# A change to a kernel

A Trainium2 kernel in raw Bass. Each change is traced through the code before it is run; then its result is given, and at the end why.

## The inputs

From the reference program:

~~~python
kernel_name = 'mk_gnn_resnorm_d1_gnn_r16_bf87d7'
_drawn_inputs = setup_inputs
def setup_inputs(seed: int=0):
    np.random.seed(seed)
    _w = jnp.asarray
    def _rec_inputs():
        import jax
        import jax.numpy as jnp
        _gk = jax.random.key(seed)
        x = 0.0002542 + 0.9999 * jax.random.normal(jax.random.fold_in(_gk, 1), (6250, 128), jnp.float32)
        src = jax.random.randint(jax.random.fold_in(_gk, 2), (100000,), 0, 6250, jnp.int32)
        dst = jnp.minimum((6250 * jax.random.uniform(jax.random.fold_in(_gk, 3), (100000,)) ** 2.0).astype(jnp.int32), 99999)
        _o = jnp.argsort(dst, stable=True)
        src = src[_o]
        dst = dst[_o]
        edge_type_4 = jax.random.randint(jax.random.fold_in(_gk, 12), (100000,), 0, 4, jnp.int32)
        return (x, src, dst, edge_type_4)
    x, src, dst, edge_type_4 = _rec_inputs()
    def _L0_gnn_setup():
        import jax, jax.numpy as jnp
        import numpy as np
        N_NODES = 6250
        N_EDGES = 40000
        D = 128
        N_REL = 4
        N_LAYERS = 3
        def _rgcn_conv(x, edge_index, edge_type, W, root, bias):
            src, dst = (edge_index[0], edge_index[1])
            x_src = x[src]
            out = x @ root + bias
            for r in range(N_REL):
                mask = (edge_type == r).astype(x.dtype)
                s = jax.ops.segment_sum(x_src * mask[:, None], dst, num_segments=N_NODES)
                c = jax.ops.segment_sum(mask, dst, num_segments=N_NODES)
                mean = s / jnp.maximum(c, 1.0)[:, None]
                out = out + mean @ W[r]
            return out
        key = jax.random.key(seed)
        k = jax.random.split(key, 6)
        edge_index = jax.random.randint(k[0], (2, N_EDGES), 0, N_NODES, dtype=jnp.int32)
        edge_type = jax.random.randint(k[1], (N_EDGES,), 0, N_REL, dtype=jnp.int32)
        x_init = jax.random.normal(k[2], (N_NODES, D), dtype=jnp.float32)
        scale = 1.0 / np.sqrt(D)
        weights = jax.random.normal(k[3], (N_LAYERS, N_REL, D, D), dtype=jnp.float32) * scale
        roots = jax.random.normal(k[4], (N_LAYERS, D, D), dtype=jnp.float32) * scale
        biases = jax.random.normal(k[5], (N_LAYERS, D), dtype=jnp.float32) * 0.01
        return {'edge_index': edge_index, 'edge_type': edge_type, 'x_init': x_init, 'weights': weights, 'roots': roots, 'biases': biases}
    _L0_gnn_all = _L0_gnn_setup()
    _L0_gnn_in = {k: v for k, v in _L0_gnn_all.items() if k in ('weights', 'roots', 'biases')}
    del _L0_gnn_all
    return {'x': x, 'src': src, 'dst': dst, 'edge_type_4': edge_type_4, 'L0_gnn_weights': _L0_gnn_in['weights'], 'L0_gnn_roots': _L0_gnn_in['roots'], 'L0_gnn_biases': _L0_gnn_in['biases']}
def setup_inputs(seed=0):
    import zlib
    import numpy as np
    out = dict(_drawn_inputs(seed))
    spreads = {}
    factors = {'L0_gnn_biases': 7.639}
    for name, (base, spread) in spreads.items():
        noise = np.random.default_rng([zlib.crc32(name.encode()), seed]).standard_normal(out[name].shape)
        drawn = base * np.exp(spread * noise) if base else spread * noise
        out[name] = jnp.asarray(drawn.astype(out[name].dtype))
    for name, factor in factors.items():
        out[name] = (out[name] * factor).astype(out[name].dtype)
    return out
~~~

## The kernel

This version passes the check below. Parts that the changes do not touch are left out, as marked.

~~~python
import math
import numpy as np
import concourse.bass as bass
import concourse.mybir as mybir
from contextlib import ExitStack
F32 = mybir.dt.float32
I32 = mybir.dt.int32
U8 = mybir.dt.uint8
BF16 = mybir.dt.bfloat16
F16 = mybir.dt.float16
F32R = mybir.dt.float32r
ALU = mybir.AluOpType
ACT = mybir.ActivationFunctionType
AX = mybir.AxisListType
P = 128
D = 128
NR = 4
NL = 3
RW = 1024
FAR = 1000000
EPS = 1e-5
# ... lines 22 to 30 stand in the diff
        self.N, self.E = N, E
        self.NP = NP = -(-E // RW)
        self.NG = NG = -(-E // 512)
        self.NT = -(-E // P)
        self.NB = NB = -(-N // P)
        node = lambda g: N * (g / NG) ** 2
        self.need = [max(0, int((node(g) - 96) // P)) for g in range(2 * NP)]
        self.win = []
# ... lines 39 to 50 left out
        for _, _, c in self.win:
# ... lines 52 to 54 left out
        self.W = [min(w, len(self.win)) for w in WINDOWS]
# ... lines 56 to 59 left out
        for w, g in zip(self.W, self.G1):
            last = self.win[w - 1][0]
            k = min(NB, max(int(node(last) + 40) // P + 2, int(node(g) + 40) // P + 1))
            self.most[last] = min(self.most[last], P * (k - 1))
            if g < NG:
# ... lines 65 to 70 stand in the diff
                self.phases.append(cur)
                cur = []
# ... lines 73 to 78 stand in the diff
    e = np.arange(P, dtype=np.float32)
    return {
# ... lines 81 to 85 left out
        "c_most": pl.most.reshape(pl.NP, 2),
        "c_iota16": np.tile(np.arange(NR * P, dtype=np.float16), (P, 1)),
# ... lines 88 to 94 stand in the diff
        if it[0] == "X":
            return 0.0, 0.7, 0.7
        if it[0] == "P":
# ... lines 98 to 104 stand in the diff
        return {"N": (0.0, 2.0, 0.0), "M": (0.5, 0.0, 0.6), "F": (0.0, 0.7, 0.0), "G": (0.9, 0.6, 0.0)}[it[0]]
    split = []
    for li in range(NL):
        W, KH, sparse = pl.W[li], pl.KH[li], pl.sparse[li]
        NS = len(sparse)
# ... lines 110 to 114 left out
        arrive, eaten, items = [], [], []
        rows = [("X", li, b) for b in reversed(range(NX)) if b not in split]
        if li:
            items += rows
        rows = [b for b in range(-(-KH // 4), NX)] if li < NL - 1 else []
        split = []
        dense = []
        bins = lambda w: [("P", w, g) for g in range(pl.win[w][0], pl.win[w][1])]
        xs = [("X", li, b) for b in range(NX)]
        if 0 in pl.built[li]:
            for n, it in enumerate(bins(0)):
                dense.append(it)
                if n % 2 and xs:
                    dense.append(xs.pop(0))
# ... lines 129 to 142 stand in the diff
            dense.append(("F", w))
        dense.append(("G", W - 1))
        pace = max(1.0, (sum(ntile) * gather - ENDING) / sum(max(cost(li, it)) for it in dense)) if li else 1.0
# ... lines 146 to 151 stand in the diff
                flush()
            items.append(it)
# ... lines 154 to 157 left out
        def flush():
            b = batches.pop(0)
# ... lines 160 to 165 stand in the diff
            if n >= NS or (n >= R and n - R >= len(eaten)):
                return False
# ... lines 168 to 170 left out
        while True:
# ... lines 172 to 175 left out
            if len(eaten) == NS and not dense:
# ... lines 177 to 179 left out
                while batches:
# ... lines 181 to 187 stand in the diff
            if rows and len(dense) < 2 and min(4 * rows[0] + 8, pl.NB) <= done:
                split.append(rows.pop(0))
# ... lines 190 to 213 left out
            elif nx and (free or nx[0] != "G") and (n == NS or nx[0] == "X" or due <= pe):
                dense.pop(0)
                if nx[0] == "G":
# ... lines 217 to 222 stand in the diff
                pe = max(pe + p, dve - 1, act - 1)
            elif n < NS or dense:
# ... lines 225 to 237 left out
def rgcn_kernel(nc, x, src, dst, typ, weights, roots, biases, c_ident, c_iota, c_tri, c_col, c_need,
                c_most, c_iota16, out):
    N, E = x.shape[0], src.shape[0]
    pl = Plan(N, E)
    NP, NG, NT, NB, NSL, TH = pl.NP, pl.NG, pl.NT, pl.NB, pl.NSL, pl.TH
# ... lines 243 to 262 stand in the diff
    sbase = [sum(len(pl.sparse[j]) for j in range(li)) for li in range(NL)]
    wbase = [sum(pl.W[:li]) for li in range(NL)]
# ... lines 265 to 267 left out
    width = [c * NB for _, _, c in pl.win]
    layers = schedule(pl, R)
# ... lines 270 to 276 stand in the diff
    t_of, lasts = {}, []
    for li, items in enumerate(layers):
        for n, it in enumerate(items):
            acc_at[li, n] = acc_total
            if it[0] == "A":
# ... lines 282 to 284 left out
                    acc_of[li, s] = acc_total
# ... lines 286 to 292 stand in the diff
            elif it[0] == "M":
# ... lines 294 to 299 stand in the diff
                t_uses.append(("s_tV", tv))
                lasts.append(it[1])
    def added(li, pos):
        k = layers[li][pos][1]
        if k < pl.KH[li]:
            return acc_at[li, pos]
        last = max([n for n, g in enumerate(pl.sparse[li]) if pl.need[g] <= k])
        return acc_of[li, ("S", last)]
    y_no = {(0, k): k for k in range(NB)}
    for li, items in enumerate(layers):
# ... lines 310 to 320 stand in the diff
    pairs, first_of, of_block, last_of = [], {}, {}, {}
    for li, it in ((li, it) for li, items in enumerate(layers) for it in items):
# ... lines 323 to 329 stand in the diff
    ctx = ExitStack()
    with ctx:
        sb = lambda name, shape, dt=F32: ctx.enter_context(nc.sbuf_tensor(name, shape, dt))
        ps = lambda name, shape: ctx.enter_context(nc.psum_tensor(name, shape, F32))
# ... lines 334 to 338 left out
        NC = -(-(NK + P) // P)
        cnt_dram = nc.dram_tensor("cnt_dram", [NC * P, 1], F32).ap()
        a_dram = [nc.dram_tensor(f"a_dram{w}", [P, NB * NR * P], F16).ap() for w in range(W)]
        ident, iota = sb("ident", [P, P]), sb("iota", [P, P])
# ... lines 343 to 358 left out
        idxc = sb("idxc", [P, NT4], I32)
# ... lines 360 to 363 left out
        B = sb("node", [P, NW])
# ... lines 365 to 371 stand in the diff
        dstc = S[:, 2:4].rearrange("p s i c -> p (s i c)")[:, 0:NT4]
        yst = sb("yst", [P, YS, (NR + 1) * D])
# ... lines 374 to 381 left out
        V = sb("V", [P, max(NR * P + OH + NPB * 4 * PBW, 4 * WB + 5 * TH + 4 * (NP + 2))])
# ... lines 383 to 387 left out
        ms = V[:, 0:NR * P]
        oh = V[:, NR * P:NR * P + OH].bitcast(F16).rearrange("p (v c) -> p v c", v=NO)
        ohs, ohk = oh[:, :, 0:P], oh[:, :, P:(1 + NR) * P]
# ... lines 391 to 395 left out
        mv = sb("mv", [P, 4, 2])
# ... lines 397 to 409 stand in the diff
        a_src, a_typ, a_idx, a_dstf, a_rel = row(0, I32), row(1, I32), row(3), row(4), row(5)
        a_dstx = U[0:NP, 2 * RX:3 * RX].bitcast(I32)
# ... lines 412 to 415 left out
        mine, high, low, a_w = row(5, I32), row(8, I32), row(9, I32), row(6)
# ... lines 417 to 424 stand in the diff
        psY = [ps("psY0", [P, 512]), ps("psY1", [P, 512])]
# ... lines 426 to 431 stand in the diff
                 "s_bd s_oh s_dn s_fd s_fp s_bc s_mb s_xa s_cv tSP tPE tACT tDVE tPOOL gd gp s_xw s_n1").split()
        q = {n: sem(n) for n in names}
        s_ring = [sem(f"s_ring{i}") for i in range(R)]
        s_yd = [sem(f"s_yd{i}") for i in range(YS)]
        s_as = [sem(f"s_as{i}") for i in range(AS)]
        s_z = [sem(f"s_z{i}") for i in range(NZ)]
        s_xs = [sem(f"s_xs{i}") for i in range(XS)]
# ... lines 439 to 445 left out
        def sum_cols(e, li, it):
            bank, j, count = bank_of[li, it]
            if j == 0 and count:
# ... lines 449 to 456 stand in the diff
            e.wait_ge(q["s_yev"], n + 1)
            e.dma_start(Y[li % 2][NR * P * k:NR * (P * k + bw[k]), :].rearrange("(n r) f -> n (r f)", r=NR),
                        yst[0:bw[k], n % YS, 0:NR * D]).then_inc(s_yd[n % YS], 16)
            if li:
                e.wait_ge(q["s_rev"], n + 1)
                e.dma_start(h_dram[li][P * k:P * k + bw[k], :], yst[0:bw[k], n % YS, NR * D:(NR + 1) * D]
                            ).then_inc(s_yd[n % YS], 16)
        def y_stored(e, li):
            for s in range(YS):
                e.wait_ge(s_yd[s], sum(store_inc(n) for n in range(s, (li + 1) * NB, YS)))
        def a_view(w, k):
            ks = pl.chunks[k]
# ... lines 469 to 471 left out
        def load_tail(e, t, ap, s):
            if FULL > EVEN:
                e.dma_start(t[EVEN:FULL, :], ap[EVEN * RW:FULL * RW].rearrange("(p j) -> p j", j=RW)).then_inc(s, 16)
            if REST:
                e.dma_start(t[FULL:FULL + 1, 0:REST], ap[FULL * RW:E].rearrange("(a j) -> a j", a=1)).then_inc(s, 16)
        N_ROW = 16 * (1 + (FULL > EVEN) + (REST > 0))
        rowcol = dst[0:FULL * RW].rearrange("(p j) -> p j", j=RW)
        def sync_engine(e):
# ... lines 480 to 501 left out
            for k in range(NB):
                store_y(e, 0, k)
                if k == NB // 2:
                    e.dma_start(wt[:, 1:3].rearrange("i l r o -> i (l r) o"), weights[1:3].rearrange("l r i o -> i (l r) o")).then_inc(q["s_w1"], 16)
# ... lines 506 to 525 left out
        def node_rows(t, k0, m, rr):
            if rr == P:
# ... lines 528 to 537 stand in the diff
                _, l, b = x_order[n]
                ks = list(range(4 * b, min(4 * b + 4, NB)))
                if n >= XS:
                    e.wait_ge(q["s_xw"], n - XS + 1)
                if l:
                    for y in (y_no[l, k] for k in ks):
                        e.wait_ge(s_yd[y % YS], stored(y))
                for a, c, rr in z_parts(ks):
                    e.dma_start(xst[0:rr, n % XS, a * P:c * P].rearrange("p (k f) -> p k f", f=D),
                                node_rows(h_dram[l], ks[a], c - a, rr)).then_inc(s_xs[n % XS], 16)
            y_stored(e, 0)
# ... lines 549 to 561 stand in the diff
                    if b >= NZ:
                        e.wait_ge(s_z[b % NZ], z_uses[b - NZ][1])
                    for a, c, rr in z_parts(ks):
                        e.dma_start(zx[0:rr, b % NZ, a:c, :], node_rows(x, ks[a], c - a, rr)).then_inc(s_z[b % NZ], 16)
# ... lines 566 to 569 left out
                for it in items:
                    if it[0] == "X":
                        n = x_no[it]
                        if it[1]:
                            x_load(n)
# ... lines 575 to 588 stand in the diff
                        b = zb
                        zb += 1
                        e.wait_ge(q["s_no"], b + 1)
                        for a, c, rr in z_parts(it[1]):
                            e.dma_start(node_rows(out, it[1][a], c - a, rr), zx[0:rr, b % NZ, a:c, :]).then_inc(s_z[b % NZ], 16)
# ... lines 594 to 606 left out
        for n, (_, g) in enumerate(sgroups):
# ... lines 608 to 610 left out
        def gather(e, n):
            li, g = sgroups[n]
            if n >= R:
                e.wait_ge(q["s_pe"], n - R + 1)
            for i, t in enumerate(tiles[g]):
                m = rows_of[t]
                at = (n % R) * 512 + i * P
                e.indirect_dma_start(ring[0:m, at:at + P], None, Y[li % 2],
                                     bass.IndirectOffsetOnAxis(ap=idxc[0:m, t:t + 1], axis=0)
                                     ).then_inc(s_ring[n % R], 16)
# ... lines 621 to 633 left out
        def pool_fast(e):
            for n in range(AHEAD, NN):
# ... lines 636 to 642 stand in the diff
            if li == 0:
# ... lines 644 to 652 stand in the diff
            if li:
                e.transpose(root[0:bw[k], P:P + D], h, ident[:])
            e.matmul(root[:, 0:bw[k]], rt[:, li, :], h, start=True, stop=True).then_inc(q["s_rm"], 1)
# ... lines 656 to 687 left out
        def tensor_engine(e):
            def xt(b):
                if b == 0:
                    e.wait_ge(q["s_c"], 16)
                    e.wait_ge(q["s_x0"], 16)
                if b == nxt0 // 4:
                    e.wait_ge(q["s_x1"], 16 * (1 + (N % P > 0)))
                t_free(e, b)
                for k in range(4 * b, min(4 * b + 4, NB)):
                    o = (k % 4) * P
                    last = e.transpose(psT[b % 2][:, o:o + bw[k]], xn[0:bw[k], k, :], ident[0:bw[k], 0:bw[k]])
                last.then_inc(q["s_st"], 1)
# ... lines 700 to 742 left out
        def pe_fast(e):
# ... lines 744 to 747 left out
            for li, items in enumerate(layers):
                for pos, it in enumerate(items):
                    if it[0] == "S":
# ... lines 751 to 754 left out
                        e.wait_ge(s_ring[n % R], ring_need[n])
                        for i, t in enumerate(tiles[g]):
                            m = rows_of[t]
                            at = (n % R) * 512 + i * P
# ... lines 759 to 767 left out
                    elif it[0] == "M":
                        w = it[1]
                        u = t_of[li, it]
                        if w in pl.built[li]:
# ... lines 772 to 778 stand in the diff
                        f = f_no[li, ("F", it[1])]
                        e.wait_ge(q["s_fd"], f + 1)
# ... lines 781 to 784 left out
                    elif it[0] == "L":
                        e.wait_ge(q["s_acc"], acc_at[li, pos])
# ... lines 787 to 793 stand in the diff
            a, b, _ = pl.win[w]
# ... lines 795 to 800 stand in the diff
                first, end = t == 4 * a, t == 4 * b - 1
# ... lines 802 to 805 left out
            last.then_inc(q["s_pu"], 1)
# ... lines 807 to 828 stand in the diff
                    last = e.matmul(bank[:], xs[0:m, s, i, :], a, start=(i == 0 and s == 0), stop=(i == NB - 1 and s == 1))
                if ends:
                    last.then_inc(q["s_dn"], 1)
            if not built:
                e.wait_ge(q["s_cv"], cc + 1)
# ... lines 834 to 836 left out
            for i in ks:
                u = t_of[li, it, i]
                t_free(e, u)
# ... lines 840 to 858 stand in the diff
                e.activation(yst[0:bw[k], n % YS, NR * D:(NR + 1) * D], root[0:bw[k], P:P + D], ACT.Copy)
            e.activation(B[:, P * k:P * k + bw[k]], root[:, 0:bw[k]], ACT.Identity,
                         bias=bt[:, li:li + 1]).then_inc(q["s_rev"], 1)
        def scalar_engine(e):
            e.dma_start(ident[:], c_ident).then_inc(q["s_c"], 16)
            e.dma_start(xn[:, 0:nxt0, :], x[0:nxt0 * P, :].rearrange("(k p) f -> p k f", p=P)).then_inc(q["s_x0"], 16)
            e.dma_start(wt[:, 0], weights[0].rearrange("r i o -> i r o")).then_inc(q["s_w0"], 16)
# ... lines 866 to 868 left out
            e.dma_start(xn[:, nxt0:nf, :], x[nxt0 * P:nf * P, :].rearrange("(k p) f -> p k f", p=P)).then_inc(q["s_x1"], 16)
            if nf < NB:
                e.dma_start(xn[0:bw[-1], NB - 1, :], x[nf * P:N, :]).then_inc(q["s_x1"], 16)
            def cp(b):
                e.wait_ge(q["s_st"], b + 1)
                n = min(4 * P, N - 4 * P * b)
                e.activation(B[:, 4 * P * b:4 * P * b + n], psT[b % 2][:, 0:n], ACT.Copy).then_inc(q["s_tA"], 1)
# ... lines 876 to 882 left out
        def act_fast(e):
            lb = 0
            for li, items in enumerate(layers):
                order = [it for it in items if it[0] == "C"]
                turned = set()
                def turn(it):
# ... lines 889 to 944 stand in the diff
                        e.activation(sd[:, 0:m], mv[:, 0:m, 1], ACT.Sqrt, bias=epst[:, 0:1]).then_inc(q["s_sd"], 1)
                        lb += 1
        def x_parts(e, it):
            n = x_no[it]
# ... lines 949 to 955 stand in the diff
                                             for _, _, c in x_order[n % XS:n + 1:XS]))
            return [(lambda s, a=a, c=c, rr=rr: xs[0:rr, s, ks[a]:ks[a] + c - a, :].rearrange("p k f -> p (k f)"),
                     xst[0:rr, n % XS, a * P:c * P]) for a, c, rr in z_parts(ks)]
        def vector_engine(e):
# ... lines 960 to 971 left out
            taken = [0]
            def small_there():
                taken[0] += 1
                e.wait_ge(q["s_small"], taken[0])
# ... lines 976 to 1163 left out
        def dve_fast(e):
# ... lines 1165 to 1177 left out
            def add(li, sums):
                for i, it in enumerate(sums):
                    g = sgroups[sbase[li] + it[1]][1] if it[0] == "S" else pl.win[it[1]][0]
                    v = e.value_load(base_ap[0:1, base_col(g):base_col(g) + 1], min_val=0, max_val=NW - P)
                    if i == 0:
# ... lines 1183 to 1187 left out
                        if in_g:
                            e.wait_ge(q["s_fp"], f_no[li, ("F", max(in_g))] + 1)
                    n = acc_of[li, it]
                    if n > 1:
                        e.wait_ge(q["s_acc"], n - 1)
                    bank, j, _ = bank_of[li, it]
                    w = B[:, bass.ds(v, P)]
                    e.tensor_tensor(w, w, part[bank][:, j * P:(j + 1) * P], ALU.add).then_inc(q["s_acc"], 1)
# ... lines 1196 to 1209 left out
            built = [0]
            def onehots(upto):
                while built[0] < min(upto, len(pairs)):
                    v = built[0]
                    w, i, j = pairs[v]
                    if v >= NO:
                        e.wait_ge(q["s_bd"], v - NO + 1)
                    at = pl.slot0[w] + i * pl.win[w][2] + j
# ... lines 1218 to 1221 left out
            def ahead(li, pos):
# ... lines 1223 to 1229 left out
            def last_stage(b, it):
                ks = it[1]
                z = zx[:, b % NZ]
                u = t_of[NL - 1, it]
# ... lines 1234 to 1240 stand in the diff
                if b:
# ... lines 1242 to 1248 left out
            def last_stage2(b, it):
                ks = it[1]
# ... lines 1251 to 1253 left out
                for j, k in enumerate(ks):
                    rr = bw[k]
# ... lines 1256 to 1258 left out
            def take(w):
                n, o = width[w], pl.slot0[w] * 1
                e.wait_ge(q["s_pu"], pl.win[w][1])
# ... lines 1262 to 1275 left out
            for li, items in enumerate(layers):
                for pos, it in enumerate(items):
# ... lines 1278 to 1291 left out
                    elif it[0] == "N":
# ... lines 1293 to 1298 stand in the diff
                        for o, s_in in parts:
                            last = e.tensor_tensor(o(1), s_in, o(0), ALU.subtract)
                        last.then_inc(q["s_xw"], 1)
                    elif it[0] == "F":
# ... lines 1303 to 1312 stand in the diff
                        lb += 1
# ... lines 1314 to 1316 left out
        def step(who, fn, dma=False):
            steps.append((who, fn, dma))
# ... lines 1319 to 1333 left out
        keyc = relc
        def dve(fn):
            step("DVE", fn)
# ... lines 1337 to 1362 left out
        def sum_tile(li):
# ... lines 1364 to 1372 left out
            step("POOL", lambda e, i: e.indirect_dma_start(
                acc_dram, bass.IndirectOffsetOnAxis(ap=g_sidx[:, 0:1], axis=0), g_comb, None,
# ... lines 1375 to 1389 stand in the diff
                step("SP", lambda e, i: e.dma_start(big, acc3[:, 0:NB, :]), True)
# ... lines 1391 to 1397 stand in the diff
                        dve(lambda e, i, blk=blk: e.tensor_scalar(blk, blk, 0.0, None, ALU.max))
# ... lines 1399 to 1420 left out
        def general(e, name):
# ... lines 1422 to 1451 left out
            if name == "DVE":
# ... lines 1453 to 1456 left out
                e.wait_ge(q["s_yev"], NB)
# ... lines 1458 to 1468 left out
def kernel(**inputs):
# ... lines 1470 to 1475 left out
    for name, a in given.items():
        arrays[f"in_{name}"] = a
        args.append(nc.dram_tensor(f"in_{name}", a.shape, mybir.dt.from_np(a.dtype), kind="ExternalInput").ap())
# ... lines 1479 to 1482 left out
~~~

## The check

Each version is built for the chip and then run in the instruction-level simulator with its race detector on. The run must end, and the outputs must be finite and agree with the reference within bounds. A version can fail by a data race, a semaphore race, a deadlock, NaN or inf, wrong values, a read of memory that it has not written, or a refusal by the build. The simulator fills memory that was never written with NaN and refuses most reads of bytes that still belong to an earlier tile. The race detector takes semaphore waits and drains, with what follows from them, as order. Queue order serves between TensorE's matmuls and transposes, except in the row-tile case below; on another engine it does not order a compute instruction's write after an earlier compute instruction's read, whatever the distance. It also counts as data races, when nothing orders them, two engines on one PSUM bank and 32-partition quadrant, reads included; two matmuls from different row tiles of one tiling mode into one bank and quadrant; and two Pool instructions in which different Q7 cores both read or both write the same 16 partitions, the cores being counted from each operand's start partition. A wait on an engine's compute instruction covers its earlier compute instructions. Most reads of SBUF or PSUM bytes last written under another tensor's name are refused, padding included.

## Change 1, to the kernel above

~~~diff
--- before.py
+++ after.py
@@ -22,9 +22,9 @@
 WINDOWS = (5, 9, 9)
 SPAN = 116
 START_PE, START_POOL = 205.0, 95.0
-CH = 4
 BANK = 4
-LAG, ENDING, BEHIND = 12.0, 50.0, 20.0
+LAG, ENDING, BEHIND, SPREAD, TURN = 12.0, 50.0, 20.0, 10.0, 6.0
+CH, PIECE, TAHEAD = 4, 2, 3
 GATHER = 1.36, 1.25
 class Plan:
     def __init__(self, N, E):
@@ -65,6 +65,7 @@
                 self.most[g] = min(self.most[g], P * k - 1)
             self.KH.append(k)
         self.chunks = [list(range(a, min(a + CH, NB))) for a in range(0, NB, CH)]
+        self.pieces = [list(range(a, min(a + PIECE, NB))) for a in range(0, NB, PIECE)]
         self.phases, cur = [], []
         for w, (a, b, _) in enumerate(self.win):
             if cur and (b - self.win[cur[0]][0]) * 4 > 110:
@@ -73,6 +74,8 @@
             cur.append(w)
         self.phases.append(cur)
         self.built = [range(self.W[li - 1] if li else 0, self.W[li]) for li in range(NL)]
+        self.second = [[(w not in self.built[li]) and (self.built[li].start - w) % 2 == 0 for w in range(self.W[li])]
+                       for li in range(NL)]
         self.SCW = max(4 * (self.win[p[-1]][1] - self.win[p[0]][0]) for p in self.phases)
 def constants(N, E):
     pl = Plan(N, E)
@@ -88,7 +91,7 @@
     }
 def schedule(pl, R):
     land = 2.5
-    NCH = len(pl.chunks)
+    NPC = len(pl.pieces)
     NX = -(-pl.NB // 4)
     layers = []
     def cost(li, it):
@@ -98,7 +101,7 @@
             c = pl.win[it[1]][2]
             return 4 * (0.12 + c * 0.04), 1.1 + 4 * (0.07 + 2 * c * pl.NB / 960), 0.0
         if it[0] == "C":
-            c, m = pl.win[it[1]][2], len(pl.chunks[it[2]])
+            c, m = pl.win[it[1]][2], len(pl.pieces[it[2]])
             if it[1] in pl.built[li]:
                 return m * (0.44 + 0.22 * c), 0.44 * m * c, 1.0 * m
             return m * 0.44, 0.0, 0.4 * m
@@ -129,14 +132,14 @@
             dense += xs + [("N", 0)]
         for w in range(W):
             nxt = bins(w + 1) if w + 1 in pl.built[li] else []
-            each = -(-len(nxt) // (NCH - 2))
-            for k in range(NCH):
+            many = len(nxt)
+            for k in range(NPC):
                 dense.append(("C", w, k))
-                if k == 0 and w:
+                if k == 6 and w:
                     dense.append(("G", w - 1))
-                dense += nxt[:each]
-                nxt = nxt[each:]
-                if k == NCH - 2:
+                while nxt and (many - len(nxt)) * (NPC - 6) < many * (k + 1):
+                    dense.append(nxt.pop(0))
+                if k == NPC - 4:
                     dense.append(("M", w))
                     if w + 1 in pl.built[li]:
                         dense.append(("N", w + 1))
@@ -146,6 +149,7 @@
         due = start
         done, late = KH, list(range(KH))
         batch, batches, added = [], [], [0, 0]
+        log = [(-1e9, 0)]
         def summed(it):
             nonlocal batch
             if not batch and len(batches) > 1:
@@ -160,6 +164,7 @@
             items.append(("A", tuple(it for it, _ in b)))
             for it, _ in b:
                 added[it[0] == "G"] += 1
+            log.append((pe, added[0]))
         def step_pool():
             nonlocal pool
             n = len(arrive)
@@ -181,7 +186,7 @@
                     flush()
             n = len(eaten)
             free = batch or len(batches) < 2
-            m = added[0]
+            m = added[0] if n == NS and not dense else max(c for t, c in log if t <= pe - SPREAD)
             full = pl.NB if m == NS else min(pl.need[sparse[m - 1]], pl.NB) if m > 1 else 0
             nx = dense[0] if dense else None
             x_done = not any(it[0] == "X" for it in dense)
@@ -217,6 +222,8 @@
                     summed(nx)
                 else:
                     items.append(nx)
+                if nx[0] == "F" and nx[1] + 1 < W and not pl.second[li][nx[1]] and not pl.second[li][nx[1] + 1]:
+                    due = max(due, pe + (TURN if li else TURN / 2))
                 p, d, a = cost(li, nx)
                 due = max(due + pace * max(p, d, a), pe - BEHIND)
                 dve, act = max(dve, pe - 4) + d, max(act, pe - 4) + a
@@ -243,20 +250,22 @@
     NT4 = NP * 8
     NW = NB * P + P
     NK = NR * N
-    R = 13
+    R = 9
     NS = 6
     SHEAD = 3
     YS = 4
     NO = 6
     AS = 2
-    XS = 3
+    XS = 2
+    AF = 6
+    TB = 3
     NZ = 4
     NPB = 2
     FULL = E // RW
     REST = E - FULL * RW
     EVEN = FULL // 16 * 16
     W = len(pl.win)
-    NCH = len(pl.chunks)
+    NCH, NPC = len(pl.chunks), len(pl.pieces)
     NX = -(-NB // 4)
     bw = [min(P, N - k * P) for k in range(NB)]
     sgroups = [(li, g) for li in range(NL) for g in pl.sparse[li]]
@@ -270,7 +279,7 @@
     acc_total = 0
     acc_at, acc_of, bank_of, t_uses = {}, {}, {}, []
     banks, ends_at = 0, []
-    ta = tv = tm = 0
+    ta = tv = tm = ny = 0
     for b in range(NX):
         ta += 1
         t_uses.append(("s_tA", ta))
@@ -286,7 +295,7 @@
                 banks += 1
                 ends_at.append(acc_total)
             elif it[0] == "C" and it[1] in pl.built[li]:
-                for i in pl.chunks[it[2]]:
+                for i in pl.pieces[it[2]]:
                     t_of[li, it, i] = len(t_uses)
                     ta += 1
                     t_uses.append(("s_tA", ta))
@@ -294,6 +303,10 @@
                 t_of[li, it] = len(t_uses)
                 tm += 1
                 t_uses.append(("s_mb", tm))
+            elif it[0] == "E":
+                t_of[li, it] = len(t_uses)
+                ny += 1
+                t_uses.append(("s_yev", NB + ny))
             elif it[0] == "L":
                 t_of[li, it] = len(t_uses)
                 tv += 1
@@ -310,11 +323,12 @@
         for it in items:
             if it[0] == "E":
                 y_no[li + 1, it[1]] = len(y_no)
-    chunk_no = {}
+    piece_no, chunk_no = {}, {}
     for li, items in enumerate(layers):
         for it in items:
             if it[0] == "C":
-                chunk_no[li, it] = len(chunk_no)
+                piece_no[li, it] = len(piece_no)
+                chunk_no.setdefault((li, it[1], it[2] // 2), len(chunk_no))
     x_order = [it for items in layers for it in items if it[0] == "X"]
     x_no = {it: n for n, it in enumerate(x_order)}
     f_no = {(li, ("F", w)): wbase[li] + w for li in range(NL) for w in range(pl.W[li])}
@@ -323,7 +337,7 @@
         if it[0] == "C" and it[1] in pl.built[li]:
             _, w, k = it
             first_of[it] = len(pairs)
-            for i in pl.chunks[k]:
+            for i in pl.pieces[k]:
                 of_block[w, i] = len(pairs)
                 pairs += [(w, i, j) for j in range(pl.win[w][2])]
             first_of[it, "end"] = last_of[w] = len(pairs)
@@ -365,7 +379,7 @@
         wt = sb("wt", [P, NL, NR, D])
         rt = sb("rt", [P, NL, D])
         bt = sb("bt", [P, NL])
-        ring = sb("ring", [P, max(R * 512, NB * P)])
+        ring = sb("ring", [P, R * 512])
         S = sb("S", [P, NS, 4, P])
         tri = S[:, 4, 0:2]
         lower, upper = tri[:, 0, :], tri[:, 1, :]
@@ -397,13 +411,14 @@
         sd = sb("sd", [P, 4])
         rs = sb("rs", [P, 4])
         epst = sb("epst", [P, 1])
-        xn = ring[:, 0:NB * P].rearrange("p (k f) -> p k f", f=D)
         zx = yst[:, :, 0:NR * D].rearrange("p s (j f) -> p s j f", f=D)
         scn = NB * pl.SCW
         RX = RW + 2
         early = 10 * RX + (scn + 1) // 2 + -(-scn // 4)
-        with nc.sbuf_tensor("rows", [P, early + P + 2 * (NP + 2)], F32) as U:
+        room = early + P + 2 * (NP + 2)
+        with nc.sbuf_tensor("rows", [P, room + NB * P], F32) as U:
             pass
+        xn = U[:, room:room + NB * P].rearrange("p (k f) -> p k f", f=D)
         onesf = U[:, early:early + P]
         carry = U[0:2, early + P:early + P + 2 * (NP + 2)].rearrange("r (a c) -> r a c", a=2)
         row = lambda i, dt=F32: U[0:NP, i * RX:i * RX + RW].bitcast(dt)
@@ -417,8 +432,11 @@
         sc = U[:, 10 * RX:10 * RX + (scn + 1) // 2].bitcast(F16)
         m8 = U[:, 10 * RX + (scn + 1) // 2:early].bitcast(U8)
         xs = sb("xs", [P, 2, NB, D], F32R)
-        afull = sb("afull", [P, 2, CH, NR * P], F32R)
+        afull = sb("afull", [P, AF, PIECE, NR * P], F32R)
         aring = sb("aring", [P, AS, CH, NR * P], F16)
+        rest = room + NB * P - (2 * NB * P + AF * PIECE * NR * P + AS * CH * NR * P // 2)
+        if rest > 0:
+            sb("rest", [P, rest])
         psGR, psRB = ps("psGR", [P, 512]), ps("psRB", [P, 512])
         psG, psR = psGR[:, 0:P], psRB[:, 0:P]
         part = [psGR, psRB]
@@ -426,6 +444,8 @@
         psT = [ps("psT0", [P, 512]), ps("psT1", [P, 512])]
         psD, psB = ps("psD", [P, 512]), ps("psB", [P, 512])
         psC = [psD, psB]
+        tbank = lambda u: (psT + psY)[u % TB]
+        banks_of = lambda li, w: psC[pl.second[li][w]]
         names = ("s_e0 s_e1 s_e2 s_k0 s_k1 s_c s_x0 s_x1 s_w0 s_w1 s_fill s_idx s_dst s_tot s_prod s_end s_car s_aw s_vio "
                  "s_tp s_tev s_fl s_small s_sm s_st s_xt s_pb s_pu "
                  "s_ym s_rm s_yev s_rev s_tA s_tV s_S s_pe s_acc s_fin s_sq s_sd s_no s_v2 s_v3 "
@@ -449,8 +469,8 @@
                 e.wait_ge(q["s_acc"], count)
             return part[bank][:, j * P:(j + 1) * P]
         def t_free(e, u):
-            if u >= 2:
-                s, count = t_uses[u - 2]
+            if u >= TB:
+                s, count = t_uses[u - TB]
                 e.wait_ge(q[s], count)
         def store_y(e, li, k):
             n = y_no[li, k]
@@ -528,10 +548,11 @@
                 return t[P * k0:P * (k0 + m), :].rearrange("(k p) f -> p k f", p=P)
             return t[P * k0:P * k0 + rr, :].rearrange("(k p) f -> p k f", k=1)
         def sp_fast(e):
+            last_piece = {cc: piece_no[li, ("C", w, min(2 * k + 1, NPC - 1))] for (li, w, k), cc in chunk_no.items()}
             def load_chunk(li, w, k):
-                cc = chunk_no[li, ("C", w, k)]
+                cc = chunk_no[li, w, k]
                 if cc >= AS:
-                    e.wait_ge(q["s_cv"], cc - AS + 1)
+                    e.wait_ge(q["s_cv"], last_piece[cc - AS] + 1)
                     e.wait_ge(s_as[cc % AS], 16 * (cc // AS))
                 e.dma_start(aring[:, cc % AS, 0:len(pl.chunks[k]), :], a_view(w, k)).then_inc(s_as[cc % AS], 16)
             def x_load(n):
@@ -549,13 +570,13 @@
             for n in range(min(XS, NX)):
                 x_load(n)
             for li, items in enumerate(layers):
-                order = [it for it in items if it[0] == "C"]
+                order = [(w, k) for w in range(pl.W[li]) for k in range(NCH)]
                 if li:
-                    before = chunk_no[li, order[0]]
+                    before = chunk_no[li, 0, 0]
                     for s in range(AS):
                         e.wait_ge(s_as[s], 16 * len(range(s, before, AS)))
-                    for it in order[0:2]:
-                        load_chunk(li, it[1], it[2])
+                    for w, k in order[0:AS]:
+                        load_chunk(li, w, k)
                 zb = 0
                 def z_load(b):
                     ks = lasts[b]
@@ -575,14 +596,18 @@
                         elif n + XS < NX:
                             x_load(n + XS)
                     elif it[0] == "C":
-                        _, w, k = it
-                        cc = chunk_no[li, it]
-                        if w in pl.built[li]:
-                            e.wait_ge(q["s_cv"], cc + 1)
+                        _, w, p = it
+                        k = p // 2
+                        cc = chunk_no[li, w, k]
+                        if w in pl.built[li] and piece_no[li, it] == last_piece[cc]:
+                            e.wait_ge(q["s_cv"], last_piece[cc] + 1)
                             e.dma_start(a_view(w, k), aring[:, cc % AS, 0:len(pl.chunks[k]), :]).then_inc(s_as[cc % AS], 16)
-                        at = w * NCH + k + 2
-                        if li and at < len(order) and order[at][1] not in pl.built[li]:
-                            load_chunk(li, order[at][1], order[at][2])
+                        wide = w * NPC + p + TAHEAD
+                        w, k = wide // NPC, wide % NPC // 2
+                        at = w * NCH + k + AS
+                        if li and at < len(order) and order[at][0] not in pl.built[li] and (
+                                piece_no[li, it] + TAHEAD == last_piece[chunk_no[li, w, k]]):
+                            load_chunk(li, *order[at])
                     elif it[0] == "E":
                         store_y(e, li + 1, it[1])
                     elif it[0] == "L":
@@ -636,7 +661,10 @@
                 if n in sbase:
                     y_stored(e, sgroups[n][0])
                 gather(e, n)
-        y_bank = lambda li, n: psY[n % 2 if li == 0 else 0]
+        def y_bank(li, k):
+            if li == 0:
+                return psY[k % 2]
+            return tbank(t_of[li - 1, ("E", k)])
         def pe_block(e, li, k):
             n = y_no[li, k]
             h = B[:, P * k:P * k + bw[k]]
@@ -644,9 +672,11 @@
                 e.wait_ge(q["s_tA"], k // 4 + 1)
             else:
                 e.wait_ge(q["s_xt"], n - NB + 1)
-            if n >= 2:
-                e.wait_ge(q["s_yev"], n - 1 if li == 0 else n)
-            e.matmul(y_bank(li, n)[0:bw[k], :], h, wt[:, li].rearrange("i r o -> i (r o)"),
+            if li:
+                t_free(e, t_of[li - 1, ("E", k)])
+            elif n >= 2:
+                e.wait_ge(q["s_yev"], n - 1)
+            e.matmul(y_bank(li, k)[0:bw[k], :], h, wt[:, li].rearrange("i r o -> i (r o)"),
                      start=True, stop=True).then_inc(q["s_ym"], 1)
             e.wait_ge(q["s_rev"], n)
             root = psR if li == 0 else psY[1]
@@ -772,7 +802,7 @@
                             e.wait_ge(q["s_n1"], w + 1)
                         t_free(e, u)
                         for r in range(NR):
-                            last = e.matmul(psT[u % 2][:, r * P:(r + 1) * P], ident[0:NR, r:r + 1].to_broadcast([NR, P]),
+                            last = e.matmul(tbank(u)[:, r * P:(r + 1) * P], ident[0:NR, r:r + 1].to_broadcast([NR, P]),
                                             cinvr[:, w, :], start=True, stop=True)
                         last.then_inc(q["s_bc"], 1)
                     elif it[0] == "G":
@@ -787,7 +817,7 @@
                         u = t_of[li, it]
                         t_free(e, u)
                         for j, k in enumerate(it[1]):
-                            last = e.transpose(psT[u % 2][0:bw[k], j * D:(j + 1) * D],
+                            last = e.transpose(tbank(u)[0:bw[k], j * D:(j + 1) * D],
                                                B[:, P * k:P * k + bw[k]], ident[:])
                         last.then_inc(q["s_fin"], 1)
         def pe_bins(e, w, g):
@@ -795,6 +825,10 @@
             n, v = width[w], g % NPB
             if g == a and w:
                 e.wait_ge(q["s_n1"], w)
+                li = [li for li in range(NL) if w in pl.built[li]][0]
+                taken = [v for v in range(pl.W[li]) if pl.second[li][v]]
+                if taken:
+                    e.wait_ge(q["s_fd"], f_no[li, ("F", taken[-1])] + 1)
             e.wait_ge(q["s_pb"], g + 1)
             for i in range(4):
                 t = 4 * g + i
@@ -807,22 +841,23 @@
         behind = []
         def pe_chunk(e, li, it):
             _, w, kc = it
-            cc = chunk_no[li, it]
-            slot = cc % 2
-            ks = pl.chunks[kc]
+            cc = piece_no[li, it]
+            slot = cc % AF
+            ks = pl.pieces[kc]
             c = pl.win[w][2]
             f = f_no[li, ("F", w)]
             if kc == 0:
-                e.wait_ge(q["s_fd"], f if li < NL - 1 else max(wbase[li], f - 1))
+                last = [v for v in range(w) if pl.second[li][v] == pl.second[li][w]]
+                e.wait_ge(q["s_fd"], f_no[li, ("F", last[-1])] + 1 if last else wbase[li])
                 if li:
                     e.wait_ge(q["s_xw"], NX * (li + 1))
             if f == 0:
                 e.wait_ge(q["s_xw"], ks[-1] // 4 + 1)
             built = w in pl.built[li]
-            bank = psD if li < NL - 1 else psC[(f - wbase[li]) % 2]
+            bank = banks_of(li, w)
             def dense(slot, i, t_at, ends):
                 m = bw[i]
-                a = afull[0:m, slot, i % CH, :]
+                a = afull[0:m, slot, i % PIECE, :]
                 if built:
                     e.wait_ge(q["s_tA"], t_uses[t_at][1])
                 for s in range(2):
@@ -840,19 +875,19 @@
                 for j in range(c):
                     v = of_block[w, i] + j
                     e.wait_ge(q["s_oh"], v + 1)
-                    e.matmul(psT[u % 2][:], ohs[:, v % NO, :], ohk[:, v % NO, :], start=(j == 0),
+                    e.matmul(tbank(u)[:], ohs[:, v % NO, :], ohk[:, v % NO, :], start=(j == 0),
                              stop=(j == c - 1)).then_inc(q["s_bd"], 1)
                 behind.append((slot, i, u, i == ks[-1]))
                 if len(behind) > 2:
                     dense(*behind.pop(0))
-            while kc == NCH - 1 and behind:
+            while kc == NPC - 1 and behind:
                 dense(*behind.pop(0))
         def act_out(e, li, k):
             n = y_no[li, k]
             e.wait_ge(q["s_ym"], n + 1)
             if n >= YS:
                 e.wait_ge(s_yd[n % YS], stored(n - YS))
-            e.activation(yst[0:bw[k], n % YS, 0:NR * D], y_bank(li, n)[0:bw[k], :], ACT.Copy).then_inc(q["s_yev"], 1)
+            e.activation(yst[0:bw[k], n % YS, 0:NR * D], y_bank(li, k)[0:bw[k], :], ACT.Copy).then_inc(q["s_yev"], 1)
             e.wait_ge(q["s_rm"], n + 1)
             root = psY[1] if li else psR
             if li:
@@ -889,56 +924,45 @@
                     if it in turned or it[1] in pl.built[li]:
                         return
                     turned.add(it)
-                    cc, m = chunk_no[li, it], len(pl.chunks[it[2]])
+                    n, cc, m = piece_no[li, it], chunk_no[li, it[1], it[2] // 2], len(pl.pieces[it[2]])
+                    o = it[2] % 2 * PIECE
                     e.wait_ge(s_as[cc % AS], 16 * (cc // AS + 1))
-                    e.wait_ge(q["s_dn"], cc - 1)
-                    e.activation(afull[:, cc % 2, 0:m, :], aring[:, cc % AS, 0:m, :], ACT.Copy).then_inc(q["s_cv"], 1)
+                    e.wait_ge(q["s_dn"], n - AF + 1)
+                    e.activation(afull[:, n % AF, 0:m, :], aring[:, cc % AS, o:o + m, :], ACT.Copy).then_inc(q["s_cv"], 1)
                 for pos, it in enumerate(items):
                     if it[0] == "E":
-                        if items[pos - 1][0] == "E":
-                            continue
-                        run = []
-                        while pos + len(run) < len(items) and items[pos + len(run)][0] == "E":
-                            run.append(items[pos + len(run)][1])
-                        for j, k in enumerate(run):
-                            e.wait_ge(q["s_acc"], added(li, pos + j))
-                            b = B[:, P * k:P * k + bw[k]]
-                            e.activation(b, b, ACT.Relu).then_inc(q["s_xt"], 1)
-                            if j:
-                                act_out(e, li + 1, run[j - 1])
-                        act_out(e, li + 1, run[-1])
+                        act_out(e, li + 1, it[1])
                     elif it[0] == "X":
                         for o, s_in in x_parts(e, it):
                             last = e.activation(o(0), s_in, ACT.Copy)
                         last.then_inc(q["s_xa"], 1)
                     elif it[0] == "C" and it[1] not in pl.built[li]:
-                        turn(it)
-                        n = it[1] * NCH + it[2] + 1
-                        if n < len(order):
-                            turn(order[n])
+                        n = it[1] * NPC + it[2]
+                        for ahead in order[n:n + TAHEAD + 1]:
+                            turn(ahead)
                     elif it[0] == "C" and it[1] in pl.built[li]:
                         _, w, kc = it
-                        cc = chunk_no[li, it]
-                        c, m = pl.win[w][2], len(pl.chunks[kc])
-                        if cc == 0:
+                        n, cc = piece_no[li, it], chunk_no[li, w, kc // 2]
+                        c, m, half = pl.win[w][2], len(pl.pieces[kc]), kc % 2 * PIECE
+                        if n == 0:
                             e.wait_ge(q["s_vio"], 1)
-                        if cc > 1:
-                            e.wait_ge(q["s_dn"], cc - 1)
-                        for j, i in enumerate(pl.chunks[kc]):
+                        if n >= AF:
+                            e.wait_ge(q["s_dn"], n - AF + 1)
+                        for j, i in enumerate(pl.pieces[kc]):
                             u = t_of[li, it, i]
                             e.wait_ge(q["s_bd"], of_block[w, i] + c)
-                            e.activation(afull[:, cc % 2, j, :], psT[u % 2][:], ACT.Copy).then_inc(q["s_tA"], 1)
+                            e.activation(afull[:, n % AF, j, :], tbank(u)[:], ACT.Copy).then_inc(q["s_tA"], 1)
                         if cc >= AS:
                             e.wait_ge(s_as[cc % AS], 16 * (cc // AS))
                         e.wait_ge(q["s_tA"], t_uses[u][1])
-                        e.activation(aring[:, cc % AS, 0:m, :], afull[:, cc % 2, 0:m, :], ACT.Copy).then_inc(q["s_cv"], 1)
+                        e.activation(aring[:, cc % AS, half:half + m, :], afull[:, n % AF, 0:m, :], ACT.Copy).then_inc(q["s_cv"], 1)
                     elif it[0] == "M":
                         u = t_of[li, it]
                         f = f_no[li, ("F", it[1])]
                         e.wait_ge(q["s_bc"], f + 1)
                         if f:
                             e.wait_ge(q["s_fp"], f)
-                        e.activation(ms, psT[u % 2][:], ACT.Copy).then_inc(q["s_mb"], 1)
+                        e.activation(ms, tbank(u)[:], ACT.Copy).then_inc(q["s_mb"], 1)
                     elif it[0] == "L":
                         m = len(it[1])
                         e.wait_ge(q["s_sq"], lb + 1)
@@ -949,7 +973,7 @@
             _, l, b = it
             ks = list(range(4 * b, min(4 * b + 4, NB)))
             if l:
-                e.wait_ge(q["s_dn"], wbase[l] * NCH)
+                e.wait_ge(q["s_dn"], wbase[l] * NPC)
             else:
                 e.wait_ge(q["s_vio"], 1)
             e.wait_ge(s_xs[n % XS], 16 * sum(len(z_parts(list(range(4 * c, min(4 * c + 4, NB)))))
@@ -1234,7 +1258,7 @@
                 e.wait_ge(q["s_fin"], b + 1)
                 e.wait_ge(s_z[b % NZ], z_uses[b][0])
                 for a, c, rr in z_parts(ks):
-                    last = e.tensor_tensor(z[0:rr, a:c, :], psT[u % 2][0:rr, a * D:c * D].rearrange("p (k f) -> p k f", f=D),
+                    last = e.tensor_tensor(z[0:rr, a:c, :], tbank(u)[0:rr, a * D:c * D].rearrange("p (k f) -> p k f", f=D),
                                            z[0:rr, a:c, :], ALU.add)
                 last.then_inc(q["s_tV"], 1)
                 e.wait_ge(q["s_tV"], t_uses[u][1])
@@ -1293,6 +1317,11 @@
                         take(it[1])
                     elif it[0] == "C" and it[1] in pl.built[li]:
                         onehots(first_of[it, "end"])
+                    elif it[0] == "E":
+                        k = it[1]
+                        e.wait_ge(q["s_acc"], added(li, pos))
+                        b = B[:, P * k:P * k + bw[k]]
+                        e.tensor_scalar(b, b, 0.0, None, ALU.max).then_inc(q["s_xt"], 1)
                     elif it[0] == "X":
                         parts = x_parts(e, it)
                         e.wait_ge(q["s_xa"], x_no[it] + 1)
@@ -1303,10 +1332,9 @@
                         w = it[1]
                         f = f_no[li, it]
                         ahead(li, pos)
-                        e.wait_ge(q["s_dn"], chunk_no[li, ("C", w, NCH - 1)] + 1)
+                        e.wait_ge(q["s_dn"], piece_no[li, ("C", w, NPC - 1)] + 1)
                         e.wait_ge(q["s_mb"], f + 1)
-                        bank = psD if li < NL - 1 else psC[(f - wbase[li]) % 2]
-                        e.tensor_tensor(ms, bank[:], ms, ALU.mult).then_inc(q["s_fd"], 1)
+                        e.tensor_tensor(ms, banks_of(li, w)[:], ms, ALU.mult).then_inc(q["s_fd"], 1)
                     elif it[0] == "L":
                         last_stage(lb, it)
                         pending = (lb, it)
@@ -1375,15 +1403,15 @@
                 compute_op=ALU.add), True)
         def general_steps():
             acc3 = acc_dram.rearrange("(k p) f -> p k f", p=P)
-            big = ring[:, 0:NB * P].rearrange("p (k f) -> p k f", f=D)
-            dve(lambda e, i: e.memset(ring[:], 0.0))
-            step("SP", lambda e, i: e.dma_start(cnt_dram.rearrange("(p c) a -> p (c a)", p=P), ring[:, 0:NC]), True)
-            dve(lambda e, i: e.tensor_scalar(U[:, 0:NT4].bitcast(I32), idxc[:], NR - 1, None, ALU.bitwise_and))
-            dve(lambda e, i: e.scalar_tensor_tensor(keyc[:], dstc[:], float(NR), U[:, 0:NT4].bitcast(I32), ALU.mult, ALU.add))
+            big = U[:, 0:NB * P].rearrange("p (k f) -> p k f", f=D)
+            dve(lambda e, i: e.memset(U[:, 0:NB * P], 0.0))
+            step("SP", lambda e, i: e.dma_start(cnt_dram.rearrange("(p c) a -> p (c a)", p=P), U[:, 0:NC]), True)
+            dve(lambda e, i: e.tensor_scalar(U[:, NB * P:NB * P + NT4].bitcast(I32), idxc[:], NR - 1, None, ALU.bitwise_and))
+            dve(lambda e, i: e.scalar_tensor_tensor(keyc[:], dstc[:], float(NR), U[:, NB * P:NB * P + NT4].bitcast(I32), ALU.mult, ALU.add))
             loop(NT, count_tile)
             loop(NT, weigh_tile)
             for li in range(NL):
-                dve(lambda e, i: e.memset(ring[:], 0.0))
+                dve(lambda e, i: e.memset(U[:, 0:NB * P], 0.0))
                 step("SP", lambda e, i: e.dma_start(acc3[:, 0:NB, :], big), True)
                 step("SP", lambda e, i: e.dma_start(acc3[:, NB:NB + 1, :], big[:, 0:1, :]), True)
                 loop(NT, lambda: sum_tile(li))
@@ -1391,7 +1419,7 @@
                 for k in range(NB):
                     w = bw[k]
                     blk = B[:, P * k:P * k + w]
-                    step("PE", lambda e, i, k=k, w=w: e.transpose(psT[0][:, 0:w], ring[0:w, P * k:P * k + P], ident[0:w, 0:w]))
+                    step("PE", lambda e, i, k=k, w=w: e.transpose(psT[0][:, 0:w], U[0:w, P * k:P * k + P], ident[0:w, 0:w]))
                     dve(lambda e, i, blk=blk, w=w: e.tensor_tensor(blk, blk, psT[0][:, 0:w], ALU.add))
                     if li < 2:
                         ln = li + 1
~~~

### Trace

1. The hunks in order.
- Constants: `PIECE`=2, `TAHEAD`=3, `SPREAD`, `TURN`.
- `Plan`: `pieces`, and `second`, which picks psD or psB per window.
- `schedule`: C items per piece; G, M and F move; flush `log`; extra `due`.
- `R` 13→9, `XS` 3→2, `AF`=6, `TB`=3.
- E items join `t_uses` on `s_yev`; `piece_no`, `chunk_no` rekeyed.
- `ring` shrinks; `xn` moves into `U`; `afull` is [P,6,2,512]; `rest` pad.
- `tbank`, `banks_of`, `t_free` depth 3.
- SP chunk loads and stores; `y_bank`, `pe_block`; M, L, C matmuls use `tbank`; `pe_bins` waits `s_fd`.
- ACT `turn` per piece; Relu moves to DVE; `s_dn` counts per piece.
- General path uses `U` in place of `ring`.

2. Numbers. N=6250, NB=49, NCH=13, NPC=25, NX=13, NP=98, NG=196. The last chunk is [48], the last piece is [48].

3. Banks. `tbank` gives psT0, psT1, psY0; psY1 stays root. The xt prelude uses `psT[b % 2]` but calls `t_free(e, b)`. Question: does depth 3 still guard a two-bank rotation?
- b=2 writes `psT[0]`; `u >= TB` is false, so no wait. Before the change it waited `t_uses[0]` = (`s_tA`,1), the `cp(0)` copy out of `psT[0]`.
- b=3 writes `psT[1]`, waits `t_uses[0]`, yet its reader is `cp(1)`, `s_tA`≥2.
- b=12 writes `psT[0]`, waits `s_tA`≥10, which is cp(9); the reader is cp(10).
`xt` and `cp` are printed and unchanged by the diff: `e.transpose(psT[b % 2][...` and `e.activation(B[...], psT[b % 2][:, 0:n], ACT.Copy).then_inc(q["s_tA"], 1)`.

4. Is there another order before xt(2)? Its other waits: `s_c`, `s_x0` at b=0, `s_x1` at one b; these are DMA loads. The calling sequence (lines 700 to 742) is left out. `pe_block(e, 0, k)` waits `s_tA >= k // 4 + 1`. If TensorE interleaves xt(0), xt(1), blocks 0..3, xt(2), then the wait `s_tA`≥1 in block 0 orders cp(0) before xt(2). If the order is xt(b+1) ahead of the blocks of b, xt(2) follows blocks 0..3 (needs cp(0)): covered. xt(3) follows blocks 4..7 (needs cp(1)): covered. With a lookahead of two or all xt first, xt(2) runs with no order after cp(0). Which form holds is not printed. On the printed lines of `xt` alone the guard is one step short. The Trainium skill, PSUM — Partial Sum Buffer, states that a TensorE write and a ScalarE read on one bank and quadrant at once is a collision.

5. First fast uses. u=13 takes `tbank(13)`=psT1, waits `t_uses[10]`; prelude's last psT1 user is b=11. u=14 takes psY0, waits `t_uses[11]`, an `s_tA` count, while psY0's last reader is `act_out` of layer-0 block 48 (`psY[48 % 2]`). u=15 takes psT0, waits `t_uses[12]`, correct. Cover: `pe_block(0,48)` waited `s_tA`≥13, closing u=13. For psY0: block 48 is followed by `wait_ge(s_rev, 48)`, which covers act_out 47 only. The u=14 matmul waits `s_oh`, and earlier `s_xw`, `s_pb`. `s_xw` follows `s_xa`, ACT's X copy in `act_fast`, which comes after the layer-0 `act_out` copies on ACT; a wait on an engine's compute instruction covers its earlier compute instructions. `pe_chunk` with f=0 waits `s_xw`≥1 first. This closes, given ACT runs all 49 blocks before `act_fast`.

6. E uses. `t_uses` entry is `NB + ny`; y_no for the first E is 49, its `act_out` raises `s_yev` to 50 = 49+1. Matches. Relu on DVE waits `s_acc`, increments `s_xt`; `pe_block` waits `n - NB + 1`. The ACT write to the same `B` block follows `s_rm`, after the three PE reads. The next DVE add on `B[ds(v,P)]` after the in-place Relu is a same-engine pair; previously ACT Relu had the same relation to adds, ordered through need bounds and later waits in left-out lines. Next-layer adds need `s_pe`, which follows `y_stored`, so they are ordered.

7. Deadlock through ACT order. `turn` runs three pieces ahead, waiting `s_dn >= n - 5`. At item n it turns n+3, needing piece n-3 done: earlier. For built pieces `behind` holds two blocks, one piece; AF=6 exceeds that. `s_cv` counts one per piece; the lookahead stops at built windows, which come last, so counts stay in piece order. `pe_chunk` waits `cc + 1` with cc the piece number.

8. SP loads. Chunks 0,1 load first. At item p=0 wait: wide=3, k=1, at=3, last_piece[1]=3 equals 0+3, so chunk 3 loads; chunk 2 needs last_piece[0]=1 = p+3, p=-2, which never occurs. Question: is chunk 2 of layer li≥1 ever loaded? For w=0: p=0 gives chunk 3, p=2 gives wide=5, k=2, chunk 4. Chunk 2 needs wide=1; wide ≥ 3 always. The first loads are `order[0:AS]`, chunks 0 and 1 only. So chunk 2 of window 0 is never loaded in layers 1 and 2.

9. Following that. Layer 0 has W=5 built windows, 65 chunks; layer 1 starts at cc=65, window 0 not built (`built[1]` = 5..8). Chunk 0: cc=65, slot 1; chunk 1: cc=66, slot 0; chunk 2: cc=67, slot 1. Layer-0 stores give slot 0 33 increments, slot 1 32. Loading 65 makes slot 1 33×16; 66 makes slot 0 34×16. `turn` of piece 4 (cc=67) waits `s_as[1] >= 16*(33+1)`=544; slot 1 stands at 528. Later loads on slot 1: cc=69 (chunk 4), which waits `s_cv >= last_piece[67]+1`, the turn of piece 5, and `s_as[1] >= 16*34`. Neither can be met without chunk 67. ACT stalls at piece 4, SP stalls at chunk 4, PE stalls on `s_cv`. No left-out line of the C branch exists: the hunk prints it whole; lines 566 to 569 lie between `z_load` and the item loop and are untouched, and the old code needed no third load there. The circle is certain on every schedule.

10. Memory. `xn` sits in `U` beyond `room`, written by DMA under `U` and read under `U`. `U` is released and aliased by `xs`, `afull`, `aring`; X and first C wait `s_vio`. room = 10260+sc+m8+128+200 words; the `win` lines that SCW needs are left out, so the total cannot be formed. Changes: ring 26624→18432 B (−8 KiB), xst one slot less (−2 KiB), afull 16→24 KiB; `U` grows by 25088 B, counted only where it exceeds 50176+24576+8192 = 82944 B. With SCW near 100, U is about 41+14.7+1.3+25 KB ≈ 82 KB, level with that. No refusal shown. F32R activation outputs and DVE `tensor_scalar` max on SBUF are legal forms.

11. Schedule. `log` starts at (-1e9, 0), so `max` is never empty. `second` for layer 1: (5−w) even, w=1,3 use psB; `pe_bins` waits F of window 3 before writing bins. Consistent.

12. Ranking. The prelude race of steps 3–4 would come first but depends on the unprinted call order, and an interleave with `pe_block` waits closes it. The missing load of chunk 2 follows from printed lines and is certain in layer 1. The forecast is a deadlock, with the psT race as the earlier alternative.

Verdict before the run: it deadlocks (chance of passing: 4 in 100).

### Result

The version deadlocked.

~~~text
DeadlockException: Deadlock detected!
simulate(): machine quiescent with 33 timeline(s) still parked — deadlock:
  core 0 I-11935: parked on SemWait { wait: SyncWait { sync_type: semaphore, id: 151, ant_name: Some("s_cv"), wait_mode: sem_ge_imm, wait_value: Some(130), wait_reg: None }, receive_overhead_ns: 29 }
  core 0 I-19962: parked on SemWait { wait: SyncWait { sync_type: semaphore, id: 175, ant_name: Some("s_as1"), wait_mode: sem_ge_imm, wait_value: Some(544), wait_reg: None }, receive_overhead_ns: 4 }
  core 0 I-27468: parked on SemWait { wait: SyncWait { sync_type: semaphore, id: 135, ant_name: Some("s_pe"), wait_mode: sem_ge_imm, wait_value: Some(139), wait_reg: None }, receive_overhead_ns: 7 }
[cut]
~~~

## Trying a fix

Steps 8 and 9 found it: `s_as1` at 544 is `turn` of piece 4, and `s_cv` at 130 is `pe_chunk` on that piece (129). Chunk 67 can load at the first C item; earlier, SP would block the `x_load` calls that ACT needs first.

~~~diff
--- before.py
+++ after.py
@@ -603,4 +603,6 @@
                             e.wait_ge(q["s_cv"], last_piece[cc] + 1)
                             e.dma_start(a_view(w, k), aring[:, cc % AS, 0:len(pl.chunks[k]), :]).then_inc(s_as[cc % AS], 16)
+                        if li and w + p == 0:
+                            load_chunk(li, *order[AS])
                         wide = w * NPC + p + TAHEAD
                         w, k = wide // NPC, wide % NPC // 2
~~~

At its first C item ACT turns pieces 0 to 3, so the waits for chunks 2 and 3 (`s_cv` 127 and 129 in layer 1) are met. Chunk 67 waits for 528 on `s_as1` and raises it to 544. Every chunk then increments its slot once, and later loads precede their turns. The remaining risk is in code past the stall that has not run, and in the `xt` guard of step 3, whose order rests on left-out lines. Chance of passing: 77 in 100.

The patched version passed the check.

The run confirms that the missing load was the fault and that the waits past the stall can be met; the patched version was not run on a chip. The patch cures it: SP issues the load at the first C item, once ACT has turned pieces 0 and 1, and `turn` of piece 4 then gets its count. It keeps the lookahead, and no part of the change is given up. It also passed with `t_free(e, b)` in `xt` unchanged, the risk that the forecast kept open.

## Why change 1 failed

Each `s_as` wait counts one DMA per chunk of its slot, so a chunk that is never loaded stops its slot for good. The rule comes from the code: the target is `16 * (cc // AS + 1)`. Before the change, `at = w * NCH + k + 2` reached chunk 2 at k=0, right after the two preloaded chunks.

A chip would hang too (not run): the Trainium skill, Debugging Trainium Hangs, names unsatisfiable semaphore waits as a cause of hangs.

The trace in hindsight. Step 8 decided it, and step 9's arithmetic held. One detail of step 1 is false: F does not move, since `dense.append(("F", w))` still follows the last C item of its window; the items that move against the C items are G, M, N and the P bins. This did not touch the forecast.

W=5 in step 9 rested on left-out `win` lines; the values in the message confirm it. Steps 4, 5 and 6 rested on left-out call order, step 10 on a guessed `SCW`. The run shows that the build found space.

The patched version keeps the short guard of step 3 and passed with the race detector on. So the printed lines of `xt` alone gave no verdict: other waits, likely those of `pe_block` that step 4 names, supply the order here.

To carry over. When the trigger or the lookahead of a prefetch changes, list the loads that the prologue and the loop issue, above all where the two meet, and check that every index a consumer waits for is loaded; where the waits count loads, as here, each must appear once.
